# Phase-one layernorm statistics: new choice of pooled groups and later aggregation of the Vector engine's groups

A Trainium2 kernel in raw Bass, reviewed for correctness before it was run.

## The reference

~~~python
import numpy as np
import jax
import jax.numpy as jnp
def _softmax(x, axis=-1):
    return jax.nn.softmax(x, axis=axis)
def _gelu(x):
    return jax.nn.gelu(x, approximate=True)
def _silu(x):
    return jax.nn.silu(x)
def _sigmoid(x):
    return jax.nn.sigmoid(x)
def _layernorm(x, axis=-1, eps=1e-05):
    m = jnp.mean(x, axis=axis, keepdims=True)
    v = jnp.var(x, axis=axis, keepdims=True)
    return (x - m) / jnp.sqrt(v + eps)
def _scatter_add(tgt, idx, src, axis=0):
    return tgt.at[idx].add(src)
def _segment_sum(src, seg, n):
    return jax.ops.segment_sum(src, seg, n)
kernel_name = 'mk_adj_preln_d1_adj_r2_5f6166'
def setup_inputs(seed: int=0):
    np.random.seed(seed)
    _w = jnp.asarray
    def _rec_inputs():
        import jax
        import jax.numpy as jnp
        _gk = jax.random.key(seed)
        x = 7.22e-05 + 1 * jax.random.normal(jax.random.fold_in(_gk, 1), (64, 128, 1024), jnp.float32)
        _a = jax.random.bernoulli(jax.random.fold_in(_gk, 2), 0.03125, (128, 128))
        _a = jnp.logical_or(_a, jnp.swapaxes(_a, -1, -2))
        _a = jnp.logical_or(_a, jnp.eye(128, dtype=bool))
        _af = _a.astype(jnp.float32)
        _af = _af * jax.random.uniform(jax.random.fold_in(_gk, 3), (128, 128), jnp.float32, 0.05, 0.27663)
        adj = _af
        return (x, adj)
    x, adj = _rec_inputs()
    def _L0_gnn_setup():
        import jax, jax.numpy as jnp
        import numpy as np
        N, B, T = (1024, 16, 128)
        key = jax.random.key(seed)
        k1, k2, k3, k4 = jax.random.split(key, 4)
        x = jax.random.normal(k1, (B, T, N), dtype=jnp.float32)
        weight = jax.random.normal(k2, (T, T), dtype=jnp.float32) * (1.0 / np.sqrt(T))
        bias = jax.random.normal(k3, (T,), dtype=jnp.float32) * 0.01
        u = jax.random.uniform(k4, (N * N, 2), dtype=jnp.float32, minval=1e-06, maxval=1.0 - 1e-06)
        gumbel = -jnp.log(-jnp.log(u))
        return {'x': x, 'weight': weight, 'bias': bias, 'gumbel': gumbel}
    _L0_gnn_all = _L0_gnn_setup()
    _L0_gnn_in = {k: v for k, v in _L0_gnn_all.items() if k in ('bias', 'gumbel')}
    del _L0_gnn_all
    return {'x': x, 'adj': adj, 'L0_gnn_bias': _L0_gnn_in['bias'], 'L0_gnn_gumbel': _L0_gnn_in['gumbel']}
def reference(x, adj, L0_gnn_bias, L0_gnn_gumbel):
    import jax
    import jax.numpy as jnp
    def _L0_gnn_ref(x, weight, bias, gumbel):
        import jax, jax.numpy as jnp
        import numpy as np
        N, B, T = (1024, 16, 128)
        xp = jnp.transpose(x, (2, 0, 1))
        n = xp.shape[0]
        xs = jax.lax.stop_gradient(xp)
        x_avg = xs.mean(axis=1)
        x_norm = x_avg / jnp.maximum(jnp.linalg.norm(x_avg, axis=-1, keepdims=True), 1e-12)
        sim = (x_norm @ x_norm.T + 1.0) * 0.5
        sim_flat = sim.reshape(-1)
        score0 = sim_flat + gumbel[:, 0]
        score1 = 1.0 - sim_flat + gumbel[:, 1]
        adj = (score0 > score1).astype(xp.dtype).reshape(n, n)
        adj_sym = jnp.clip(adj + adj.T, 0.0, 1.0)
        nmask = jnp.clip(adj_sym + jnp.eye(n, dtype=xp.dtype), 0.0, 1.0)
        common = nmask @ nmask.T
        max_common = common.max()
        valid = adj_sym * (common > 1.0).astype(xp.dtype) > 0
        struct = jnp.where(valid, common / max_common * common, 0.0)
        W = adj * struct
        deg = W.sum(axis=0)
        dinv = jnp.where(deg > 0, deg ** (-0.5), 0.0)
        Wn = dinv[:, None] * W * dinv[None, :]
        xw = jnp.einsum('nbt,to->nbo', xp, weight)
        out = jnp.einsum('sd,sbt->dbt', Wn, xw) + bias
        return jnp.transpose(out, (1, 2, 0))
    h = jnp.maximum(_layernorm(x, axis=-1), 0.0)
    x = x + _L0_gnn_ref(h, adj, L0_gnn_bias, L0_gnn_gumbel)
    return x
_drawn_inputs = setup_inputs
def setup_inputs(seed=0):
    import zlib
    import numpy as np
    out = dict(_drawn_inputs(seed))
    spreads = {}
    factors = {'L0_gnn_bias': 6.683, 'L0_gnn_gumbel': 5.902}
    for name, (base, spread) in spreads.items():
        noise = np.random.default_rng([zlib.crc32(name.encode()), seed]).standard_normal(out[name].shape)
        drawn = base * np.exp(spread * noise) if base else spread * noise
        out[name] = jnp.asarray(drawn.astype(out[name].dtype))
    for name, factor in factors.items():
        out[name] = (out[name] * factor).astype(out[name].dtype)
    return out
~~~

## The kernel before

This version passed the check below.

Parts that the change does not touch are left out, as marked.

~~~python
from contextlib import ExitStack
import concourse.bass as bass
from concourse import mybir
ALU = mybir.AluOpType
ACT = mybir.ActivationFunctionType
AX_X = mybir.AxisListType.X
F32 = mybir.dt.float32
F16 = mybir.dt.float16
P = 128
BODY1 = 16
KEPT = (0, 8)
KEEP_AFTER = (4, 11)
NORM_GROUPS = tuple((j, 2) for j in range(0, BODY1, 2))
LAST_GROUPS = NORM_GROUPS[:-1] + ((BODY1 - 2, 1), (BODY1 - 1, 1))
POOLED = (1, 3, 6)
BODY = 8
RESIDENT = 0
GUMBEL_SLOTS = 7
POOL_MARGINS = 6
EPS = 1e-5
NORM_MIN = 1e-12
TINY = 1e-30
COMMON_SCALE = 0.125
W_SCALE = 1024.0
Y_SCALE = 256.0
A_SCALE = 2.0 ** 14
DEGREE_SCALE = 2.0 ** -24
def gnn_kernel(nc, x, adj, bias, gumbel, out):
    B, T, N = x.shape
    C = N // P
    H = 512
    TRIPS1, TRIPS = B // BODY1, B // BODY
    NG, HS = len(NORM_GROUPS), 8
    PAIRS = BODY // 2
    HC = C // 2
    NK, QC = len(KEPT), 2
    assert T == P and N == 2 * H and B % BODY == B % BODY1 == 0 and NK * TRIPS1 == TRIPS and PAIRS % 2 == 0 and RESIDENT == 0
    gumbel_rows = gumbel.rearrange("(c p d) g -> c p (d g)", p=P, d=N)
    bias_col = bias.rearrange("(t o) -> t o", o=1)
    with ExitStack() as ctx:
        def sb(name, shape, dt=F32):
            return ctx.enter_context(nc.sbuf_tensor(name, shape, dt))
        def sem(name):
            return ctx.enter_context(nc.semaphore(name))
        xring = sb("xring", [P, BODY, N])
        hring = sb("hring", [P, 5, N])
        ybuf = sb("ybuf", [P, 7, N])
        zbuf = sb("zbuf", [P, 4, N])
        obuf = sb("obuf", [P, 4, N])
        a16 = sb("a16", [P, 2, 7, HC, H], F16)
        p5 = sb("p5", [P, H])
        xw_res = sb("xw_res", [P, TRIPS, N])
        ident = sb("ident", [P, P])
        ident16 = sb("ident16", [P, P], F16)
        ones = sb("ones", [P, P])
        zeros = sb("zeros", [P, P])
        w = sb("w", [P, P])
        w_inv = sb("w_inv", [P, P])
        w_unit = sb("w_unit", [P, P])
        w16 = sb("w16", [P, 2, P], F16)
        w_sum = sb("w_sum", [P, 1])
        bias_sb = sb("bias_sb", [P, 1])
        stats = sb("stats", [P, 4, 12])
        moments = sb("moments", [P, BODY1, 2])
        var_eps = sb("var_eps", [P, 4])
        neg_mean = sb("neg_mean", [P, 4])
        eps = sb("eps", [P, 4])
        minus_one = sb("minus_one", [P, 4])
        neg_half = sb("neg_half", [P, C])
        neg_quarter = sb("neg_quarter", [P, C])
        rstd = sb("rstd", [P, B])
        nbias = sb("nbias", [P, B])
        norm2 = sb("norm2", [P, C])
        rnorm = sb("rnorm", [P, C])
        degree = sb("degree", [P, C])
        degree_min = sb("degree_min", [P, C])
        has_deg = sb("has_deg", [P, C])
        q_raw = sb("q_raw", [P, C])
        qf = sb("qf", [P, C])
        row_count = sb("row_count", [P, C])
        alone = sb("alone", [P, C])
        col2 = sb("col2", [P, 2])
        top = sb("top", [1, 2])
        top_b = sb("top_b", [P, 2])
        k0 = sb("k0", [P, 2])
        w_count = sb("w_count", [P, 2])
        kappa2 = sb("kappa2", [P, 1])
        least = sb("least", [P, 2])
        halves2 = sb("halves2", [P, 2])
        least_pow = sb("least_pow", [P, 2])
# ... lines 91 to 105 left out
        def tile16(half, mat, k):
            return a16[:, half, mat, 2 * k:2 * k + 2, :].rearrange("p c n -> p (c n)")
        sim_flat = xring[:, 4:8, :].rearrange("p a n -> p (a n)")
        sim_start = [sum(C - 1 - m for m in range(k)) * P for k in range(C)]
        def sim_copy(k, c):
            a = sim_start[k] + (c - k - 1) * P
            return sim_flat[:, a:a + P]
        masked = [tile16(half, mat, k) for half, mat in ((0, 5), (1, 5), (1, 3), (1, 4)) for k in (0, 1)]
        count16 = [tile16(c // 4, 1 + c // 2 % 2, c % 2) for c in range(C)]
# ... lines 115 to 127 left out
        LO, HI = slice(0, H), slice(H, N)
        ps = ctx.enter_context(nc.psum_tensor("ps", [P, 8, H], F32))
# ... lines 130 to 144 left out
        FIRST_OUT = ((0, LO, ps_a[0]), (1, LO, ps_b[0]), (0, HI, ps_d[0]), (1, HI, ps_a[1]))
        s_consts = sem("consts_loaded")
        s_bias = sem("bias_loaded")
        s_x1 = [sem(f"x1_loaded{j}") for j in range(BODY1)]
        s_gum = [sem(f"gumbel_loaded{k}") for k in range(C)]
        s_x2 = [sem(f"x2_loaded{j}") for j in range(BODY)]
# ... lines 151 to 156 left out
        s_awake = sem("scalar_engine_awake")
        s_bn = sem("bn_stats_done")
        s_bnseen = sem("bn_stats_seen")
        s_bn4 = sem("bn_stats_for_pool_done")
        s_mom = sem("moments_ready")
        s_pchain = sem("pool_chain")
        s_norm = sem("norms_ready")
        s_h = sem("h_ready")
        s_hpe = sem("h_summed_by_tensor")
# ... lines 166 to 226 left out
        def before(i, j):
            return sum(k not in EARLY for k in range(1, j)) if isinstance(i, int) and i == 0 else (
                (BODY - 1) * i + j - 1 - len(EARLY))
        ALL_NORMS = NG * TRIPS1 + len(LAST_GROUPS)
        parts = [p5[:, 24 * k:24 * k + 24].rearrange("p (b k) -> p b k", b=2) for k in range(len(POOLED))]
        plain3 = [stats[:, 0:2, :], stats[:, 2:4, :], p5[:, 224:248].rearrange("p (b k) -> p b k", b=2)]
        two_means = p5[:, 80:84].rearrange("p (b k) -> p b k", b=2)
# ... lines 234 to 237 left out
        by_batch = neg_half_mean.rearrange("p (b o) -> p b o", o=1).broadcast_to([P, 2, 4])
        def pooled(i, g):
            return g == POOLED[0] or g in POOLED and not (isinstance(i, int) and i == TRIPS1 - 1)
        def plain(i, q):
            if isinstance(i, int) and i == TRIPS1 - 1:
                return plain3[{0: 0, 2: 1, 3: 0, 4: 2, 5: 1, 6: 0}[q]]
            rank = [k for k in range(NG) if k not in POOLED].index(q)
            return plain3[2 if rank == NG - len(POOLED) - 1 else rank % 2]
        def moments_before(g, i):
            return sum(n for k, (_, n) in enumerate(groups_of(i)[:g]) if not pooled(i, k))
        def chain_before(g, i):
            return sum(13 if pooled(i, k) else 3 for k in range(g))
        MOMENTS, CHAIN = BODY1 - 2 * len(POOLED), 3 * NG + 10 * len(POOLED)
        def groups_of(i):
            return LAST_GROUPS if isinstance(i, int) and i == TRIPS1 - 1 else NORM_GROUPS
        def norm_group(j, i=0):
            return [a + n > j for a, n in groups_of(i)].index(True)
        GROUPS = ((0, 2), (2, 1), (3, 2), (5, 2))
        A12 = 6
        EARLY = (1, 2, 4, 5, 6)
        FIRST, SECOND = (0, A12, 1, 2), (3, 4, 5, 6)
        @block.sync
        def _(sp):
            for q in s_store:
                sp.sem_inc(q, 16)
            sp.dma_start(w[:], adj).then_inc(s_consts, 16)
            sp.dma_start(x1[0], x[0]).then_inc(s_x1[0], 16)
            sp.dma_start(x1[1], x[1]).then_inc(s_x1[1], 16)
            for j in range(2, BODY1):
                sp.dma_start(x1[j], x[j]).then_inc(s_x1[j], 16)
            def load1(i, j):
                sp.wait_ge(s_h, BODY1 * (i - 1) + j + 1)
                sp.dma_start(x1[j], x[BODY1 * i + j]).then_inc(s_x1[j], 16)
            def load_gumbel(c):
                sp.dma_start(gum[c], gumbel_rows[c]).then_inc(s_gum[c], 16)
            with sp.Fori(1, TRIPS1 - 1) as i:
                for j in range(BODY1):
                    load1(i, j)
            for j in range(BODY1):
                load1(TRIPS1 - 1, j)
            for c in range(C):
                load_gumbel(c)
# ... lines 280 to 309 left out
        def _(pool):
# ... lines 311 to 325 left out
            def norms(i, g):
                a, n = groups_of(i)[g]
                done = 10 + CHAIN * i + chain_before(g, i)
                if not pooled(i, g):
                    pool.wait_ge(s_mom, MOMENTS * i + moments_before(g + 1, i))
                    nc.gpsimd.tensor_tensor(var_eps[:, 0:n], moments[:, a:a + n, 1], eps[:, 0:n],
                                            ALU.add).then_inc(s_pchain, 1)
                    nc.gpsimd.tensor_tensor(neg_mean[:, 0:n], moments[:, a:a + n, 0], minus_one[:, 0:n],
                                            ALU.mult).then_inc(s_pchain, 1)
                    done += 2
                else:
                    at = POOLED.index(g)
                    by_part = parts[at].rearrange("p b (k f) -> p b k f", f=3)
                    part_mean, part_m2 = by_part[:, :, :, 1], by_part[:, :, :, 2]
                    pool.wait_ge(s_bn4, 4 * (len(POOLED) * i + at + 1))
                    nc.gpsimd.tensor_tensor(two_means, part_mean[:, :, 0:2], part_mean[:, :, 2:4],
                                            ALU.add).then_inc(s_pchain, 1)
# ... lines 343 to 365 left out
                pool.wait_ge(s_pchain, done)
                r = rstd[:, bass.ds(BODY1 * i + a, n)]
                nc.gpsimd.tensor_tensor(r, var_eps[:, 0:n], neg_half[:, 0:n], ALU.pow).then_inc(s_pchain, 1)
                pool.wait_ge(s_pchain, done + 1)
                nc.gpsimd.tensor_tensor(nbias[:, bass.ds(BODY1 * i + a, n)], neg_mean[:, 0:n], r,
                                        ALU.mult).then_inc(s_norm, 1)
                pool.wait_ge(s_norm, NG * (i + 1) + g + 1)
            pool.sem_inc(s_norm, NG)
            norms(0, 0)
            pool.wait_ge(s_wchain, 5)
            nc.gpsimd.tensor_copy(w16[:, 0, :], w_inv[:]).then_inc(s_w16, 1)
            pool.wait_ge(s_w16, 1)
            nc.gpsimd.tensor_tensor(w16[:, 1, :], w_inv[:], w16[:, 0, :], ALU.subtract).then_inc(s_w16, 1)
            for g in range(1, NG):
                norms(0, g)
            with pool.Fori(1, TRIPS1 - 1) as i:
                for g in range(NG):
                    norms(i, g)
            for g in range(len(LAST_GROUPS)):
                norms(TRIPS1 - 1, g)
            for g in range(C // QC):
                cols = slice(g * QC, (g + 1) * QC)
# ... lines 388 to 413 left out
            nc.gpsimd.tensor_tensor(k0[:, 1:2], k0[:, 1:2], k0[:, 1:2], ALU.mult).then_inc(s_k0, 1)
            pool.sem_inc(s_zs, 4)
            z_sums(1)
            for g in (2, 3):
# ... lines 418 to 436 left out
        def _(act):
            def relu1(i, j):
                act.wait_ge(s_norm, NG * (i + 1) + norm_group(j, i) + 1)
                last = (j + BODY1 - HS) % BODY1
                trip = i + 1 if j >= HS else i
                act.wait_ge(s_hpe, BODY1 * trip + last + 1)
                t = BODY1 * i + j
                nc.scalar.activation(h1[j % HS], x1[j], ACT.Relu, bias=nbias[:, bass.ds(t, 1)],
                                     scale=rstd[:, bass.ds(t, 1)]).then_inc(s_h, 1)
# ... lines 446 to 450 left out
            nc.scalar.activation(awake[:], zeros[:, 0:1], ACT.Copy).then_inc(s_awake, 1)
            act.sem_inc(s_xw1used, 1)
            act.sem_inc(s_v, 3)
            def relus(i):
                for j in range(BODY1):
                    relu1(i, j)
                    if j in KEEP_AFTER and not (isinstance(i, int) and j == KEEP_AFTER[1]):
                        keep(NK * i + KEEP_AFTER.index(j))
            with act.Fori(0, TRIPS1 - 1) as i:
                relus(i)
            relus(TRIPS1 - 1)
            def relu2_wide(i, q, b):
                i, q = i + q // PAIRS, q % PAIRS
                j = 2 * q + b
                n = (BODY - 1) * i + j - 1
                first = isinstance(i, int) and i == 0 and j in x_first
                src = x_first[j] if first else xring[:, j, :]
                if first:
# ... lines 469 to 477 left out
            def relu2_high(i, q, b):
                i, q = i + q // PAIRS, q % PAIRS
                j = 2 * q + b
                first = isinstance(i, int) and i == 0 and j in x_first
                src = x_first[j] if first else xring[:, j, :]
                t = BODY * i + j
# ... lines 484 to 489 left out
            def z_of(i, q, b):
                i, q = i + q // PAIRS, q % PAIRS
                j, r = 2 * q + b, PAIRS * i + q
                if b == 0:
                    act.wait_ge(s_y, 4 * r + 4)
                if isinstance(i, int) and i == 0 and j == 2:
                    act.wait_ge(s_second, 1)
                    src = xw_second.rearrange("p (m n) -> p m n", m=2)
                elif j == RESIDENT:
                    src = xw_res[:, bass.ds(i, 1), :].rearrange("p a (m n) -> p (a m) n", m=2)
                else:
                    act.wait_ge(s_xw2, (BODY - 1) * i + j + 2)
                    early = isinstance(i, int) and i == 0 and j in ps_early
                    src = (ps_early[j] if early else ps_xw2).rearrange("p (m n) -> p m n", m=2)
                dst = z[:, 1:3, :] if b == 0 else z[:, 0:4:3, :]
# ... lines 505 to 521 left out
            def partial(i, q, k):
                r = PAIRS * i + q
                later = isinstance(r, int) and r == 2
                if k == 0 and later:
                    act.wait_ge(s_alo, 14)
                elif k == (2 if later else 0):
                    act.wait_ge(s_store[2 * (q % 2)], 16 * ((PAIRS // 2) * i + q // 2 + 1))
                    if not later:
                        act.wait_ge(s_store[2 * (q % 2) + 1], 16 * ((PAIRS // 2) * i + q // 2 + 1))
                if k == 1:
                    act.wait_ge(s_c, 4 * r + 6)
                made = (1, 3, 4) if isinstance(r, int) and r == 1 else (1, 2, 3)
                act.wait_ge(s_mm, 14 + 7 * r + made[k])
                dst = (side if later else o[q % 2][0][:, 0:H], p5[:], o[q % 2][0][:, H:N])[k]
# ... lines 536 to 538 left out
            def act_pair(i, q, ahead1, ahead2):
                first_loop = isinstance(i, int) and i == 0 and q == 2
                partial(i, q, 0)
                if first_loop:
                    partial(i, q, 1)
                if ahead1:
                    z_of(i, q + 1, 0)
                    y_high(i, q + 1, 0)
                if not first_loop:
                    partial(i, q, 1)
                if ahead2:
# ... lines 550 to 569 left out
            for g in range(C // QC):
                if g == 0:
                    act.wait_ge(s_havg, TRIPS1)
                elif g == HC // QC:
                    act.wait_ge(s_hpe, BODY1 * (TRIPS1 + 1))
                m = slice(g * QC * P, (g + 1) * QC * P)
                nc.scalar.activation(ST[:, m], ps_avg[:, m], ACT.Copy).then_inc(s_ST, 1)
            z_of(0, 0, 1)
            keep(NK * TRIPS1 - 1)
            for g in range(C // QC):
                m = slice(g * QC * P, (g + 1) * QC * P)
# ... lines 581 to 679 left out
        def _(pe):
            pe.sem_inc(s_hpe, BODY1)
            pe.sem_inc(s_mm, 14)
            pe.sem_inc(s_xw2, 2)
            pe.wait_ge(s_wabs, 1)
            pe.wait_ge(s_ident, 2)
# ... lines 686 to 696 left out
            def kept(i, j):
                h = h1[j % HS]
                pe.wait_ge(s_h, BODY1 * i + j + 1)
                pe.wait_ge(s_xw1used, NK * i + KEPT.index(j) + 1)
                for c in range(C):
# ... lines 702 to 704 left out
            def turned_sums(i):
                for j in range(BODY1):
                    h = h1[j % HS]
                    if j in KEPT and not (isinstance(i, int) and i > 0 and j == KEPT[1]):
                        kept(i, j)
                    pe.wait_ge(s_h, BODY1 * i + j + 1)
                    if j in (1, 2) and isinstance(i, int) and i == 0:
                        first = ps_xw2 if j == 1 else ps_second
                        for c in range(C):
# ... lines 714 to 716 left out
                    for c in range(C):
                        mm = nc.tensor.matmul(ps_avg[:, c * P:(c + 1) * P], h[:, c * P:(c + 1) * P], ident[:],
                                              start=False, stop=True, is_transpose=True, skip_group_check=True)
                        if j == BODY1 - 1 and c == HC - 1:
                            mm.then_inc(s_havg, 1)
                    mm.then_inc(s_hpe, 1)
            turned_sums(0)
            with pe.Fori(1, TRIPS1 - 1) as i:
                turned_sums(i)
            turned_sums(TRIPS1 - 1)
            kept(TRIPS1 - 1, KEPT[1])
            def first_xw(j, a=0, b=C):
                pe.wait_ge(s_fh, j - 3)
                for c in range(a, b):
                    mm = nc.tensor.matmul(ps_early[j][:, c * P:(c + 1) * P], first_h[j][:, c * P:(c + 1) * P], w_inv[:],
                                          start=True, stop=True, skip_group_check=True)
                return mm
            def sim_part(c, a, b):
                return nc.tensor.matmul(ps_sim[c][:, a:b], xn[:, c * P:(c + 1) * P], xn[:, a:b], start=True, stop=True,
                                        skip_group_check=True)
            def sim_direct(c):
                if c == 2:
                    pe.wait_ge(s_xw1used, NK * TRIPS1 + 1)
                elif c == 3:
                    pe.wait_ge(s_z, 1)
# ... lines 742 to 755 left out
            def first_row(g):
                pe.wait_ge(s_xn, g + 1)
                return sim_part(0, g * QC * P, (g + 1) * QC * P)
            pe.wait_ge(s_second, 1)
            stay_awake(ps[:, 5, 0:P], 2)
# ... lines 761 to 784 left out
            def sym_part(c, k):
                return nc.tensor.matmul(ps_sym[c % 4][:, k * P:(k + 1) * P], adjm[:, k, c * P:(c + 1) * P], ident16[:],
                                        start=(c % 2 == 1 and k == (0 if c >= HC else HC)), stop=True, skip_group_check=True)
            for k in range(C):
# ... lines 789 to 813 left out
            def xw_of(i, q, b):
                i, q = i + q // PAIRS, q % PAIRS
                j = 2 * q + b
                if j == RESIDENT:
                    return
                pe.wait_ge(s_hlo, before(i, j) + 2)
                if isinstance(i, int) and i == 0 and j == 3:
                    pe.wait_ge(s_w16, 2)
                pe.wait_ge(s_z, BODY * i + j)
                if isinstance(i, int) and i == 0 and j == 3:
                    pe.wait_ge(s_cnt, 1)
                for c in range(C):
# ... lines 826 to 832 left out
            def counted(c):
                if c >= 2:
                    pe.wait_ge(s_m, c - 1)
                for k in range(C):
# ... lines 837 to 839 left out
                    for m in (0, 1):
                        a, b = max(c * P, m * H), (m + 1) * H
                        if a < b:
                            mm = nc.tensor.matmul(ps_com[c % 2][:, a:b], nmask[:, k, c * P:(c + 1) * P],
                                                  nmask[:, k, a:b], start=(k == 0), stop=(k == C - 1),
                                                  skip_group_check=True)
                return mm
            def mirrored(c):
                pe.wait_ge(s_copy, c)
                for k in range(c):
                    mm = nc.tensor.matmul(ps_com[c % 2][:, k * P:(k + 1) * P], count16[k][:, c * P:(c + 1) * P],
                                          ident16[:], start=True, stop=True, skip_group_check=True)
                return mm
            def squared(c, half):
                pe.wait_ge(s_m, c + 1 + (half if c == C - 1 else 0))
                for k in range(half * HC, (half + 1) * HC):
                    mk = masked[c][:, k * P:(k + 1) * P]
                    mm = nc.tensor.matmul(ps_diag[:, k * P:(k + 1) * P], mk, mk, start=(c == 0 and k % HC == 0),
                                          stop=(c == C - 1), skip_group_check=True)
                return mm
            counted(0).then_inc(s_com, 1)
            turn(0)
# ... lines 862 to 904 left out
                for k, mat in enumerate(FIRST):
                    for part, cs in enumerate(((0,), (1,), (2,), (3,)) if k == 0 else ((0, 1), (2, 3))):
                        pe.wait_ge(s_alo, part + 1 if k == 0 else 2 * k + part + 3)
                        for b in (0, 1):
                            u = ((0, 3), (1, 2))[k // 2][b]
                            bank = FIRST_OUT[2 * (k % 2) + b][2]
                            for c in cs:
                                for yk, ak in ((0, 0), (0, 1), (1, 0)):
                                    mm = nc.tensor.matmul(bank, y16[:, 0, yk, u, c * P:(c + 1) * P],
                                                          a16[:, ak, mat, c, :], start=(k < 2 and c == yk == ak == 0),
                                                          stop=(k >= 2 and c == HC - 1 and yk == 1),
                                                          skip_group_check=True)
                            if cs[-1] == HC - 1 and k + b > 0:
                                mm.then_inc(s_mm, 1)
            def second_pair():
                def made(mat):
                    pe.wait_ge(s_alo, 11 + SECOND.index(mat))
                pe.wait_ge(s_y, 9)
                pe.wait_ge(s_c, 8)
                product(1, 0, 0, ps_b, True)
                pe.wait_ge(s_first, 4)
                product(1, 1, 1, ps_a, True)
                pe.wait_ge(s_y, 11)
                made(3)
                product(1, 3, 3, ps_d, True)
                pe.wait_ge(s_v, 4)
                made(4)
                product(1, 4, 4, ps_b, False)
                pe.wait_ge(s_y, 12)
                pe.wait_ge(s_v, 5)
                product(1, 6, 2, ps_d, False)
                pe.wait_ge(s_v, 6)
                made(5)
                product(1, 5, 5, ps_b, False)
                made(6)
                product(1, 2, 6, (None, ps_a[0]), True)
            def pe_pair(i, q, ahead1):
                r = PAIRS * i + q
                pe.wait_ge(s_y, 4 * r + 5)
                pe.wait_ge(s_c, 4 * r + 4)
                product(q, 0, 0, ps_b, True)
                if ahead1 and not (isinstance(r, int) and r == 2):
                    xw_of(i, q + 1, 0)
                pe.wait_ge(s_y, 4 * r + 7)
                product(q, 3, 3, ps_d, True)
                pe.wait_ge(s_v, 3 * r + 1)
                product(q, 4, 4, ps_b, False)
                if ahead1:
                    xw_of(i, q + 1, 1)
                pe.wait_ge(s_y, 4 * r + 8)
                pe.wait_ge(s_v, 3 * r + 2)
                product(q, 6, 2, ps_d, False)
                pe.wait_ge(s_v, 3 * r + 3)
                product(q, 5, 5, ps_b, False)
                if isinstance(r, int) and r == 2:
                    pe.wait_ge(s_c, 16)
                product(q, 1, 1, ps_a, True)
                pe.wait_ge(s_c, 4 * r + 10)
                product(q, 2, 6, ps_b, False)
            first_pair()
            pe.wait_ge(s_e, 2 * C)
            second_pair()
            for q in range(2, PAIRS):
                pe_pair(0, q, True)
            with pe.Fori(1, TRIPS - 1) as i:
                for q in range(PAIRS):
                    pe_pair(i, q, True)
            for q in range(PAIRS):
                pe_pair(TRIPS - 1, q, q + 1 < PAIRS)
        @block.vector
        def _(dve):
            dve.sem_inc(s_c, 12)
            dve.sem_inc(s_y, 4)
            dve.sem_inc(s_hlo, 1)
            nc.vector.memset(zeros[:], 0.0).then_inc(s_wchain, 1)
            def stats_of(i, q):
                by_pool = pooled(i, q)
                if by_pool:
                    dve.wait_ge(s_norm, NG * i + q + 1)
                for j in (2 * q, 2 * q + 1):
                    dve.wait_ge(s_x1[j], 16 * (i + 1))
                    to = parts[POOLED.index(q)][:, j % 2, :] if by_pool else plain(i, q)[:, j % 2, :]
                    for m in range(2):
                        nc.vector.bn_stats(to[:, 6 * m:6 * m + 6],
                                           x1[j][:, m * H:(m + 1) * H]).then_inc(s_bn4 if by_pool else s_bn, 1)
                if not by_pool:
                    dve.wait_ge(s_norm, NG * i + q + 1)
                    dve.wait_ge(s_bn, 2 * (MOMENTS * i + moments_before(q + 1, i)))
                    dve.sem_inc(s_bnseen, 1)
                    for j in (2 * q, 2 * q + 1):
                        nc.vector.bn_aggr(moments[:, j, :], plain(i, q)[:, j % 2, :]).then_inc(s_mom, 1)
            dve.wait_ge(s_consts, 16)
            nc.vector.scalar_tensor_tensor(out=w_abs, in0=w[:], scalar=-1.0, in1=w[:], op0=ALU.mult,
                                           op1=ALU.max).then_inc(s_wabs, 1)
            stats_of(0, 0)
            dve.wait_ge(s_wsum, 1)
            nc.vector.tensor_scalar(w_inv[:], ps_w[:, 0:P], TINY, None, ALU.max).then_inc(s_wchain, 1)
            nc.vector.tensor_scalar(w_sum[:], ps_w[:, P:P + 1], TINY, None, ALU.max).then_inc(s_wchain, 1)
            dve.wait_ge(s_wchain, 3)
            nc.vector.reciprocal(w_unit[:], w_inv[:]).then_inc(s_wchain, 1)
            dve.wait_ge(s_wchain, 4)
            nc.vector.scalar_tensor_tensor(out=w_inv[:], in0=w_unit[:], scalar=W_SCALE, in1=w[:], op0=ALU.mult,
                                           op1=ALU.mult).then_inc(s_wchain, 1)
            for q in range(1, BODY1 // 2):
                stats_of(0, q)
            with dve.Fori(1, TRIPS1 - 1) as i:
                for q in range(BODY1 // 2):
                    stats_of(i, q)
            for q in range(BODY1 // 2 - 1):
                stats_of(TRIPS1 - 1, q)
            for j in (BODY1 - 2, BODY1 - 1):
                dve.wait_ge(s_x1[j], 16 * TRIPS1)
                for m in range(2):
                    nc.vector.bn_stats(stats[:, j % 4, 6 * m:6 * m + 6],
                                       x1[j][:, m * H:(m + 1) * H]).then_inc(s_bn, 1)
                dve.wait_ge(s_norm, NG * TRIPS1)
                dve.wait_ge(s_bn, 2 * (MOMENTS * (TRIPS1 - 1) + j - 1))
                nc.vector.bn_aggr(moments[:, j, :], stats[:, j % 4, :]).then_inc(s_mom, 1)
            def margin_of(c):
                dve.wait_ge(s_gum[c], 16)
                nc.vector.tensor_tensor(margin[c], g1[c], g0[c], ALU.subtract).then_inc(s_margin, 1)
            dve.wait_ge(s_norm, ALL_NORMS)
            for c in range(C - POOL_MARGINS):
                margin_of(c)
            dve.wait_ge(s_xw2, 4)
            nc.vector.tensor_copy(xw_second, ps_second).then_inc(s_second, 1)
            def squares_of(g):
                dve.wait_ge(s_ST, g + 1)
                for c in range(g * QC, (g + 1) * QC):
                    m = slice(c * P, (c + 1) * P)
                    nc.vector.scalar_tensor_tensor(out=sq[:, m], in0=ST[:, m], scalar=1.0 / B ** 2, in1=ST[:, m],
                                                   op0=ALU.mult, op1=ALU.mult,
                                                   accum_out=norm2[:, c:c + 1]).then_inc(s_n2, 1)
                dve.wait_ge(s_n2, (g + 1) * QC)
                cols = slice(g * QC, (g + 1) * QC)
                nc.vector.tensor_scalar(norm2[:, cols], norm2[:, cols], NORM_MIN ** 2, None, ALU.max).then_inc(s_n2s, 1)
            def scaled(g):
                dve.wait_ge(s_rn, g + 1)
                m = slice(g * QC * P, (g + 1) * QC * P)
                by_chunk = rnorm[:, g * QC:(g + 1) * QC].rearrange("p (c o) -> p c o", o=1).broadcast_to([P, QC, P])
                nc.vector.scalar_tensor_tensor(out=xnT[:, m].rearrange("p (c n) -> p c n", c=QC),
                                               in0=ST[:, m].rearrange("p (c n) -> p c n", c=QC), scalar=1.0 / B,
                                               in1=by_chunk, op0=ALU.mult, op1=ALU.mult).then_inc(s_xnT, 1)
            squares_of(0)
            squares_of(1)
            squares_of(2)
            scaled(0)
            squares_of(3)
            scaled(1)
            scaled(2)
            scaled(3)
            for c in range(C):
                dve.wait_ge(s_sim, c + 1)
                if c < C - 1:
                    dve.wait_ge(s_simcopy, c + 1)
                if c < C - POOL_MARGINS:
                    dve.wait_ge(s_margin, c + 1)
                else:
                    dve.wait_ge(s_pmargin, c + POOL_MARGINS - C + 1)
                nc.vector.tensor_tensor(adjm[:, c, :], ps_sim[c], margin[c], ALU.is_gt).then_inc(s_adj, 1)
            dve.wait_ge(s_adj, C)
            for c in range(1, C, 2):
                dve.wait_ge(s_sym, c + 1)
                nc.vector.scalar_tensor_tensor(out=nmask[:, c, :], in0=ps_sym[c % 4], scalar=1.0, in1=adjm[:, c, :],
                                               op0=ALU.min, op1=ALU.max,
                                               accum_out=row_count[:, c:c + 1]).then_inc(s_mask[1], 1)
# ... lines 1071 to 1078 left out
            def h_low(i, q, b):
                i, q = i + q // PAIRS, q % PAIRS
                j = 2 * q + b
                if j == RESIDENT:
                    return
                n = before(i, j)
                dve.wait_ge(s_h32, n + 1)
# ... lines 1086 to 1207 left out
            def upper0(i, q):
                r, ob = PAIRS * i + q, o[q % 2][0]
                dve.wait_ge(s_mm, 14 + 7 * r + (5 if isinstance(r, int) and r == 1 else 4))
                dve.wait_ge(s_v, 3 * r + 3)
                nc.vector.scalar_tensor_tensor(out=ob[:, HI], in0=ps_d[q % 2], scalar=w_out[:, 0:1], in1=ob[:, HI],
                                               op0=ALU.mult, op1=ALU.add).then_inc(s_c, 1)
            def upper1(i, q):
                r, ob = PAIRS * i + q, o[q % 2][1]
                if isinstance(r, int) and r == 1:
                    dve.wait_ge(s_hhi, before(0, BODY - 1) + 1)
                if isinstance(r, int) and r == 2:
                    dve.wait_ge(s_store[1], 32)
                dve.wait_ge(s_mm, 14 + 7 * r + (6 if isinstance(r, int) and r == 1 else 5))
                dve.wait_ge(s_v, 3 * r + 2)
                nc.vector.scalar_tensor_tensor(out=ob[:, HI], in0=ps_b[q % 2], scalar=w_out[:, 0:1], in1=p5[:],
                                               op0=ALU.mult, op1=ALU.add).then_inc(s_c, 1)
            def add_x(i, q, b):
                j, ob = 2 * q + b, o[q % 2][b]
                if j >= 2 or not isinstance(i, int) or i > 0:
                    dve.wait_ge(s_c, 8 + 4 * (PAIRS * i + q) + 3 + b)
                else:
# ... lines 1229 to 1231 left out
            def lower0(i, q):
                r, ob = PAIRS * i + q, o[q % 2][0]
                part = side if isinstance(r, int) and r == 2 else ob[:, LO]
                dve.wait_ge(s_mm, 14 + 7 * r + 6)
                nc.vector.scalar_tensor_tensor(out=ob[:, LO], in0=ps_a[q % 2], scalar=w_out[:, 0:1], in1=part,
                                               op0=ALU.mult, op1=ALU.add).then_inc(s_c, 1)
            def lower1(i, q):
                r, ob = PAIRS * i + q, o[q % 2][1]
                dve.wait_ge(s_mm, 14 + 7 * r + 7)
                if isinstance(r, int) and r == 1:
                    dve.wait_ge(s_lower, 1)
                    nc.vector.scalar_tensor_tensor(out=ob[:, LO], in0=ps_a[0], scalar=w_out[:, 0:1], in1=ob[:, LO],
                                                   op0=ALU.mult, op1=ALU.add).then_inc(s_c, 1)
                    return
                nc.vector.tensor_scalar(ob[:, LO], ps_b[q % 2], w_out[:, 0:1], bias_sb[:, 0:1], ALU.mult,
                                        ALU.add).then_inc(s_c, 1)
            def dve_pair(i, q, ahead1, ahead2):
# ... lines 1249 to 1254 left out
                upper0(i, q)
                early = isinstance(i, int) and i == 0 and q == 2
                if early:
                    upper1(i, q)
                if ahead2:
                    h_low(i, q + 2, 1)
                if not early:
                    upper1(i, q)
                if ahead1:
# ... lines 1264 to 1306 left out
_INS = ["x", "adj", "L0_gnn_bias", "L0_gnn_gumbel"]
_OUTS = [((64, 128, 1024), "float32")]
def kernel(**inputs):
# ... lines 1310 to 1315 left out
    for name in _INS:
        a = _np.ascontiguousarray(inputs[name])
        arrays[f"in_{name}_dram"] = a
        args.append(nc.dram_tensor(f"in_{name}_dram", a.shape, _mybir.dt.from_np(a.dtype), kind="ExternalInput").ap())
    for i, (shape, dtype) in enumerate(_OUTS):
        dt = _mybir.dt.from_np(_np.dtype(dtype))
        args.append(nc.dram_tensor(f"out_{i}_dram", shape, dt, kind="ExternalOutput").ap())
    gnn_kernel(nc, *args)
    r = _run(nc, [arrays], core_ids=[0])
    got = tuple(r.results[0][f"out_{i}_dram"] for i in range(len(_OUTS)))
    return got[0]
~~~

## The change

The Vector engine used to issue a plain group's `bn_stats`, wait for them, and aggregate at once, so it stood idle for its own pipeline in every such group. The change moves the wait and the two `bn_aggr` into `moments_of`, which normally runs after the first batch of the next group, so that the wait is already met when it is reached. The groups handed to GpSimd become 1, 4 and 7, so the last plain group of a full trip also has a group behind it. The first group of the kernel and the last pair group of the last trip still aggregate at once.

~~~diff
--- before.py
+++ after.py
@@ -11,9 +11,9 @@
 KEPT = (0, 8)
 KEEP_AFTER = (4, 11)
 NORM_GROUPS = tuple((j, 2) for j in range(0, BODY1, 2))
 LAST_GROUPS = NORM_GROUPS[:-1] + ((BODY1 - 2, 1), (BODY1 - 1, 1))
-POOLED = (1, 3, 6)
+POOLED = (1, 4, 7)
 BODY = 8
 RESIDENT = 0
 GUMBEL_SLOTS = 7
 POOL_MARGINS = 6
@@ -976,24 +976,31 @@
             dve.sem_inc(s_c, 12)
             dve.sem_inc(s_y, 4)
             dve.sem_inc(s_hlo, 1)
             nc.vector.memset(zeros[:], 0.0).then_inc(s_wchain, 1)
+            def waits_a_batch(i, q):
+                last_pair = BODY1 // 2 - (2 if isinstance(i, int) and i == TRIPS1 - 1 else 1)
+                return q < last_pair and not (isinstance(i, int) and i == 0 and q == 0)
+            def moments_of(i, q):
+                dve.wait_ge(s_norm, NG * i + q + 1)
+                dve.wait_ge(s_bn, 2 * (MOMENTS * i + moments_before(q + 1, i)))
+                dve.sem_inc(s_bnseen, 1)
+                for j in (2 * q, 2 * q + 1):
+                    nc.vector.bn_aggr(moments[:, j, :], plain(i, q)[:, j % 2, :]).then_inc(s_mom, 1)
             def stats_of(i, q):
                 by_pool = pooled(i, q)
                 if by_pool:
                     dve.wait_ge(s_norm, NG * i + q + 1)
                 for j in (2 * q, 2 * q + 1):
+                    if j == 2 * q + 1 and q > 0 and not pooled(i, q - 1) and waits_a_batch(i, q - 1):
+                        moments_of(i, q - 1)
                     dve.wait_ge(s_x1[j], 16 * (i + 1))
                     to = parts[POOLED.index(q)][:, j % 2, :] if by_pool else plain(i, q)[:, j % 2, :]
                     for m in range(2):
                         nc.vector.bn_stats(to[:, 6 * m:6 * m + 6],
                                            x1[j][:, m * H:(m + 1) * H]).then_inc(s_bn4 if by_pool else s_bn, 1)
-                if not by_pool:
-                    dve.wait_ge(s_norm, NG * i + q + 1)
-                    dve.wait_ge(s_bn, 2 * (MOMENTS * i + moments_before(q + 1, i)))
-                    dve.sem_inc(s_bnseen, 1)
-                    for j in (2 * q, 2 * q + 1):
-                        nc.vector.bn_aggr(moments[:, j, :], plain(i, q)[:, j % 2, :]).then_inc(s_mom, 1)
+                if not by_pool and not waits_a_batch(i, q):
+                    moments_of(i, q)
             dve.wait_ge(s_consts, 16)
             nc.vector.scalar_tensor_tensor(out=w_abs, in0=w[:], scalar=-1.0, in1=w[:], op0=ALU.mult,
                                            op1=ALU.max).then_inc(s_wabs, 1)
             stats_of(0, 0)
~~~

## The check

The check is the build for the chip, then a run in the instruction-level simulator with its race detector on. The run must end, and the outputs must be finite and agree with the reference within bounds. The ways it can end:

A. it passes
B. a data race: two accesses to the same memory (SBUF, PSUM or DRAM) that nothing orders, a PSUM bank conflict among them
C. a semaphore race: a wait that different increments can meet, or an increment or clear that is not ordered with a wait and can change what the wait sees
D. deadlock or hang: instructions wait on each other for ever, whether the build finds the cycle, the simulator stops, or the run times out
E. NaN or inf turns up in an output or on the way
F. wrong values: finite, but they differ from the reference by more than the check allows
G. a read of memory that was never written or still holds another tile's data, or an access out of bounds
H. the build refuses the kernel: no space, an operand or instruction that the hardware rules do not allow, or a check of the builder such as low-precision accumulation
I. the chip stops the program with an error

## The review, before the run

**Counts.** `MOMENTS` = 16 − 6 = 10 and `CHAIN` = 24 + 30 = 54, as before.
- A full trip has plain groups 0, 2, 3, 5, 6. Each gives 4 `s_bn`, 2 `s_mom` and 1 `s_bnseen`.
- `moments_of(i, q)` waits for `s_bn` 20i+4, +8, +12, +16, +20. These are the totals once that group's `bn_stats` finish. The next group's first batch may add 2 more, from the same in-order engine, which is harmless.
- The last trip pools only group 1, so six plain pairs bring `s_bn` to 60 + 24 = 84. Batch 14 then waits for 2·(30+13) = 86, which matches.
- `s_bn4` rises by 4 per pooled group in the order 1, 4, 7, matching `4 * (len(POOLED) * i + at + 1)`.
- `ALL_NORMS` = 41 = 8 + 24 + 9.

**Every group aggregated once.** Groups 0, 2, 3, 5, 6 of a full trip run inside groups 1, 3, 4, 6, 7; in the last trip group 4 is plain too and runs inside group 5. Group (0,0) and the last trip's group 6 run at once. None is lost or doubled.

**Deadlock.** The delayed aggregation now also sits behind `s_x1[2q]` and, for a pooled successor, `s_norm` ≥ 8i+q+1. Both depend only on the norms and relus of trip i−1, whose moments come earlier in the Vector program. No cycle found.

**x1, moments, parts.** The reload of `x1[j]` waits on `s_h`, reached through `s_norm` and then `s_mom` or `s_bn4`, so it still follows the reads. Rewriting `moments` or `parts` still waits for the previous trip's norms. Safe.

**Plain statistics buffers: the least trusted place.** `plain` gives groups 0, 2, 3, 5, 6 the buffers 0, 1, 0, 1, 2. It was not changed.

In the old order each group waited on `s_bn` after its own `bn_stats`. That wait also covered the previous plain group's `bn_aggr`, which the in-order engine issued earlier. A buffer was therefore safe to rewrite when neighbouring plain groups used different ones. The third buffer for the odd cycle, the map `{0: 0, 2: 1, 3: 0, 4: 2, 5: 1, 6: 0}` and the tail's `j % 4` all meet exactly that rule.

The new order in trips 1 and 2 is:
- batches 0, 1 write buffer 0; batch 2 goes to `parts[0]`
- `moments_of(i, 0)`: wait `s_bn` ≥ 20i+4, then `bn_aggr` reads buffer 0
- batch 3 goes to `parts[0]`; batches 4, 5 write buffer 1, with no aggregation here because group 1 is pooled
- batch 6 writes buffer 0, slot 0
- only then does `moments_of(i, 2)` wait for `s_bn` ≥ 20i+8

Between the `bn_aggr` of batch 0 and the `bn_stats` of batch 6, the Vector engine waits only on `s_x1[3]` to `s_x1[6]`. Those loads follow relus of trip i−1 and say nothing of this trip's `bn_aggr`. So `stats[:, 0, 0:6]` is read and rewritten with program order alone between them. The last trip repeats this. Trip 0 is covered by the `s_wchain` waits after `stats_of(0, 0)`.

The other reuses hold. Batch 7 follows the group 2 wait. Batch 10 (buffer 1) follows the group 3 wait. The next trip's batch 0 follows the group 5 wait, and its batch 4 follows the group 6 wait. In the last trip, batches 10, 12 and 14 are each preceded by a covering wait.

Whether this counts depends on how the detector treats a same-engine write after a read. The kernel suggests it needs a wait: the three-buffer rotation has no other use, and `pool.wait_ge(s_norm, NG * (i + 1) + g + 1)` ending `norms` protects only the reuse of `neg_mean`. The Trainium skill's VectorE page says the drain between Vector operations is not a data-visibility fence, though its measured failures are reads after writes. Six intervening `bn_stats` make corrupted values unlikely.

**Numerics.** The formulas are unchanged; only which groups take the pooled path moves. No NaN source found.

Chances: A 0.27, B 0.63, C 0.03, D 0.03, E 0.01, F 0.01, G 0.01, H 0.01, I 0.00.

Forecast: B.

## The result

The version failed with a data race.

~~~text
RaceCondition: Single-core race (core 0)
WRITE(stats) without proper synchronization with prior op READ(stats) which is DVE instruction #55, but this WRITE is only synchronized with DVE instructions through #52.
Prior Instruction I-4946 : DVE BNStatsAggregate out=[dt.float32@moments_set:[[32, 128], [1, 2]]] in=[dt.float32@stats_set:[[48, 128], [1, 12]]]  update:S[moments_ready]++1
Current Instruction I-4958 : DVE BNStats wait:S[x1_loaded6]>=R[DVE_tmp_4919] out=[dt.float32@stats_set:[[48, 128], [1, 6]]] in=[dt.float32@xring_set+6144:[[8192, 128], [1, 512]]]  update:S[bn_stats_done]++1
~~~

## The repair

A later version passed the same check. Against the failing version:

~~~diff
--- before.py
+++ after.py
@@ -984,18 +984,20 @@
                 dve.wait_ge(s_norm, NG * i + q + 1)
                 dve.wait_ge(s_bn, 2 * (MOMENTS * i + moments_before(q + 1, i)))
                 dve.sem_inc(s_bnseen, 1)
                 for j in (2 * q, 2 * q + 1):
                     nc.vector.bn_aggr(moments[:, j, :], plain(i, q)[:, j % 2, :]).then_inc(s_mom, 1)
             def stats_of(i, q):
                 by_pool = pooled(i, q)
                 if by_pool:
                     dve.wait_ge(s_norm, NG * i + q + 1)
+                elif not isinstance(i, int) or MOMENTS * i + moments_before(q, i) > 2:
+                    dve.wait_ge(s_mom, MOMENTS * i + moments_before(q, i) - 2)
                 for j in (2 * q, 2 * q + 1):
                     if j == 2 * q + 1 and q > 0 and not pooled(i, q - 1) and waits_a_batch(i, q - 1):
                         moments_of(i, q - 1)
                     dve.wait_ge(s_x1[j], 16 * (i + 1))
                     to = parts[POOLED.index(q)][:, j % 2, :] if by_pool else plain(i, q)[:, j % 2, :]
                     for m in range(2):
                         nc.vector.bn_stats(to[:, 6 * m:6 * m + 6],
                                            x1[j][:, m * H:(m + 1) * H]).then_inc(s_bn4 if by_pool else s_bn, 1)
                 if not by_pool and not waits_a_batch(i, q):
@@ -1014,18 +1016,19 @@
                                            op1=ALU.mult).then_inc(s_wchain, 1)
             for q in range(1, BODY1 // 2):
                 stats_of(0, q)
             with dve.Fori(1, TRIPS1 - 1) as i:
                 for q in range(BODY1 // 2):
                     stats_of(i, q)
             for q in range(BODY1 // 2 - 1):
                 stats_of(TRIPS1 - 1, q)
             for j in (BODY1 - 2, BODY1 - 1):
+                dve.wait_ge(s_mom, MOMENTS * (TRIPS1 - 1) + moments_before(BODY1 // 2 - 2, TRIPS1 - 1))
                 dve.wait_ge(s_x1[j], 16 * TRIPS1)
                 for m in range(2):
                     nc.vector.bn_stats(stats[:, j % 4, 6 * m:6 * m + 6],
                                        x1[j][:, m * H:(m + 1) * H]).then_inc(s_bn, 1)
                 dve.wait_ge(s_norm, NG * TRIPS1)
                 dve.wait_ge(s_bn, 2 * (MOMENTS * (TRIPS1 - 1) + j - 1))
                 nc.vector.bn_aggr(moments[:, j, :], stats[:, j % 4, :]).then_inc(s_mom, 1)
             def margin_of(c):
                 dve.wait_ge(s_gum[c], 16)
~~~

## Which parts matter

Each of these was run through the same check:

- only the part of the repair at lines 993 to 993 (from `for j in (2 * q, 2 * q + 1):`) of the failing version: passed the check
- only the part of the repair at lines 1023 to 1023 (from `dve.wait_ge(s_x1[j], 16 * TRIPS1)`) of the failing version: failed with a data race, as before

## Why

**The fault.** The change moved the `s_bn` wait from the end of a group into `moments_of`, which now normally runs after the first batch of the next group. The buffer choice in `plain`, which was not changed, gives groups 0, 2, 3, 5, 6 of a full trip the buffers 0, 1, 0, 1, 2. Group 3 therefore starts writing buffer 0 before group 2's wait, and after trip 0 that wait was the only thing that would have covered group 0's `bn_aggr`.

**The arithmetic.** Number the Vector engine's instructions from 1, leaving waits and `sem_inc` out.
- Trip 0 and the setup around it take #1 to #48.
- In trip 1, batches 0 and 1 are #49 to #52, and batch 2 is #53 and #54.
- `moments_of(1, 0)` then waits for `s_bn` ≥ 2·(10 + 2) = 24. Trip 0 gave 20, so 24 is reached at #52.
- The two `bn_aggr` are #55 and #56. #55 reads `stats[:, 0, :]` and writes `moments[:, 0, :]`.
- Batch 3 is #57 and #58, and batches 4 and 5 are #59 to #62.
- Batch 6 starts at #63 and writes `stats[:, 0, 0:6]`.

Between #55 and #63 the Vector engine waits only on `s_x1[3]` to `s_x1[6]`. The load behind `s_x1[6]` followed a relu of trip 0, so it covers no Vector instruction of trip 1. The newest completion the engine has observed is #52. This matches the message: a read by #55, a write "only synchronized with DVE instructions through #52", and a current instruction that waits on `x1_loaded6`. The register in that wait also places it in the `Fori` body.

The old code waited on `s_bn` after each plain group's own `bn_stats`. Those were issued after the previous plain group's `bn_aggr`, so the wait covered that read too.

Trip 0 is safe because group 0 is aggregated at once and the `s_wchain` waits follow. Trip 2 and the last trip have the same shape as trip 1 by reading. The message names one pair only.

**The repair.** The run of its parts decides. The `elif` in `stats_of` alone passed. It adds `dve.wait_ge(s_mom, MOMENTS * i + moments_before(q, i) - 2)` before a plain group's `bn_stats`.
- For group 3 of trip 1 this is 10 + 4 − 2 = 12: the ten of trip 0 and both `bn_aggr` of group 0.
- The "− 2" leaves out group 2, whose `bn_aggr` has not been issued yet, so the wait cannot block itself.
- `s_mom` is incremented by the reading instruction itself. This is a real ordering of read before write, so it cures the race.
- The same line also waits before groups that were already ordered. Only group 3 needs it, in trips 1, 2 and the last, by reading.

The second wait, before `dve.wait_ge(s_x1[j], 16 * TRIPS1)`, failed alone with the race as before, and the repair passes without it. It waits for 30 + 10 = 40 moments. Group 6's immediate `moments_of` has already waited for `s_bn` ≥ 84, which covers batch 13, issued after group 5's `bn_aggr`. It is redundant for this check.

**Not settled.** A changed buffer rotation that keeps group 3 off buffer 0 might also do; not run. No run shows output values of the failing version.

## On a chip

Probably only the checker objects: seven Vector instructions (#56 to #62) stand between the read and the overwrite on one in-order queue. The Trainium skill's VectorE page says the drain between operations is not a data-visibility fence, but the failures it measured are reads after writes. Nothing shown measures a write after a read at this distance, so harm on a chip is neither shown nor excluded.

## The review in hindsight

The review was right in both letter and place. The deciding step was to list the batches in their new order and ask what the engine waits on between two uses of one buffer: "Between the `bn_aggr` of batch 0 and the `bn_stats` of batch 6, the Vector engine waits only on `s_x1[3]` to `s_x1[6]`." The message names exactly that pair.

It also worked out why the old order was safe, which showed that the untouched `plain` depended on the line being moved. Its claim that batch 14 of the last trip was already covered agrees with the part run in which the extra wait there was not needed.

Two small gaps remain. Its list of other reuses says nothing about the third buffer, in `p5`. It also left open whether the detector accepts program order on one engine; carrying its counts on to instruction numbers would have shown the last observed completion (#52) lying before the read (#55), though not how the detector judges that.

## What to carry to other kernels

When a wait is moved later to hide a pipeline, list everything the old wait ordered, including reads by earlier instructions on the same engine, and not only the result it names. Then walk each rotating buffer in the new issue order and find, for every reuse, a wait that covers the last reader. The race detector did not take program order on the Vector engine as ordering a write after a read; a wait on the semaphore that the reader itself increments satisfied it.
